# A change to a kernel

A Trainium2 kernel in raw Bass. Each change is traced through the code before it is run; then its result is given, and at the end why.

## The inputs

From the reference program:

~~~python
kernel_name = 'mk_dlrm_tower_d1_rec_r8_c8d6f2'
~~~

The reference program's inputs, by name, type and shape:

~~~text
r_gnn_feature: float32 [1024, 128]
ids: int32 [1024, 33]
tbl_0: float32 [1250, 128]
tbl_1: float32 [1000, 128]
tbl_2: float32 [125000, 128]
tbl_3: float32 [1250, 128]
tbl_4: float32 [1000, 128]
tbl_5: float32 [1250, 128]
tbl_6: float32 [1000, 128]
tbl_7: float32 [1000, 128]
tbl_8: float32 [12500, 128]
tbl_9: float32 [1000, 128]
tbl_10: float32 [1250, 128]
tbl_11: float32 [1000, 128]
tbl_12: float32 [1250, 128]
tbl_13: float32 [1250, 128]
tbl_14: float32 [1250, 128]
tbl_15: float32 [1000, 128]
tbl_16: float32 [1250, 128]
tbl_17: float32 [1250, 128]
tbl_18: float32 [12500, 128]
tbl_19: float32 [1000, 128]
tbl_20: float32 [1250, 128]
tbl_21: float32 [1000, 128]
tbl_22: float32 [1000, 128]
tbl_23: float32 [12500, 128]
tbl_24: float32 [1250, 128]
tbl_25: float32 [1250, 128]
tbl_26: float32 [12500, 128]
tbl_27: float32 [12500, 128]
tbl_28: float32 [1000, 128]
tbl_29: float32 [1000, 128]
tbl_30: float32 [1000, 128]
tbl_31: float32 [12500, 128]
tbl_32: float32 [12500, 128]
W_top1: float32 [384, 512]
b_top1: float32 [512]
W_top2: float32 [512, 256]
b_top2: float32 [256]
W_top3: float32 [256, 1]
L0_rec_attn_W: float32 [128, 128]
L0_rec_attn_b: float32 [128]
~~~

## The kernel

This version passes the check below.

~~~python
import concourse.bass as bass
from concourse import mybir
from contextlib import ExitStack
BATCH, FIELDS, DIM, GNN = 1024, 33, 128, 128
VOCAB = [1250, 1000, 125000, 1250, 1000, 1250, 1000, 1000, 12500, 1000, 1250, 1000, 1250, 1250, 1250, 1000, 1250,
         1250, 12500, 1000, 1250, 1000, 1000, 12500, 1250, 1250, 12500, 12500, 1000, 1000, 1000, 12500, 12500]
HIDDEN1, HIDDEN2 = 512, 256
def dlrm_tower_kernel(nc, gnn_t, ids, tables, w_top1, b_top1, w_top2, b_top2, w_top3, attn_w_t, attn_b, out):
    fp32, fp32r, int32, uint32 = mybir.dt.float32, mybir.dt.float32r, mybir.dt.int32, mybir.dt.uint32
    ALU, ACT, AX = mybir.AluOpType, mybir.ActivationFunctionType, mybir.AxisListType
    P = 128
    TILES = BATCH // P
    SHIFTS = (FIELDS - 1) // 2
    PAIRS = SHIFTS * FIELDS
    HALF = PAIRS // 2
    WRAPPED = FIELDS + SHIFTS
    GROUPS, QUADS = 4, P // 4
    ITERS = QUADS // 2
    ROWS = 2 * GROUPS
    UNITS = ROWS // 2
    FINAL = 16
    FSTEPS = P // FINAL
    CHUNK = FINAL // 2
    EVEN = FIELDS + 1
    PARTS = 3 * FIELDS
    TGROUPS = (FIELDS + 3) // 4
    SPLIT = UNITS - 1
    LOW_PART_STEPS = 3
    LOW_FIELDS = FIELDS // LOW_PART_STEPS
    STEP_SLOTS = 8
    U_WEIGHTS, U_FINAL, U_NEXT = 2, 3, 12
    U_LOOKUPS = 11
    GATHERS = FIELDS // U_LOOKUPS
    SPLIT = UNITS // 2
    FULL = UNITS - SPLIT
    LOW_PART_STEPS = 3
    LOW_FIELDS = FIELDS // LOW_PART_STEPS
    STEP_SLOTS = 6
    assert GATHERS * U_LOOKUPS == FIELDS and U_NEXT + 1 + LOW_PART_STEPS == ITERS and U_FINAL + FSTEPS < U_NEXT
    low_scratch = nc.dram_tensor("low_scratch", (BATCH, FIELDS, DIM), fp32).ap()
    raw_scratch = nc.dram_tensor("raw_scratch", (BATCH, FIELDS, DIM), fp32).ap()
    with ExitStack() as ctx:
        def sb(name, shape, dt=fp32):
            return ctx.enter_context(nc.sbuf_tensor(name, shape, dt))
        def sem(name):
            return ctx.enter_context(nc.semaphore(name))
        index = sb("index", [P, FIELDS], int32)
        rows = sb("rows", [P, FIELDS, DIM])
        low = sb("low", [P, 2, LOW_FIELDS, DIM])
        fields = sb("fields", [P, 2, P, WRAPPED])
        inner = sb("inner", [P, UNITS, 2, PAIRS])
        inner_high = sb("inner_high", [P, SPLIT, 2, PAIRS], fp32r)
        inner_low = sb("inner_low", [P, SPLIT, 2, PAIRS], fp32r)
        fm = sb("fm", [P, 2, GROUPS, PAIRS])
        gnn = sb("gnn", [P, BATCH])
        gnn_col = sb("gnn_col", [P, 2, GROUPS, QUADS])
        zeros = sb("zeros", [P, GROUPS])
        weights = sb("weights", [P, FIELDS * (WRAPPED + 1)])
        weight_parts = sb("weight_parts", [P, FIELDS, PARTS], fp32r)
        weights_t = sb("weights_t", [P, EVEN, P], fp32r)
        field_parts = sb("field_parts", [P, 2, CHUNK, DIM], fp32r)
        weighted = sb("weighted", [P, FINAL, FIELDS])
        attn_out = sb("attn_out", [P, BATCH])
        ident = sb("ident", [P, P])
        attn_w = sb("attn_w", [P, GNN])
        attn_w_high = sb("attn_w_high", [P, GNN], fp32r)
        attn_w_low = sb("attn_w_low", [P, GNN], fp32r)
        attn_bias = sb("attn_bias", [P, 1])
        w1 = sb("w1", [P, 3, HIDDEN1])
        w2 = sb("w2", [P, HIDDEN1 // P, HIDDEN2])
        w3 = sb("w3", [P, HIDDEN2 // P])
        b1 = sb("b1", [P, HIDDEN1 // P])
        b2 = sb("b2", [P, HIDDEN2 // P])
        neg_max = sb("neg_max", [P, 2])
        total = sb("total", [P, 2])
        result = sb("result", [1, BATCH])
        h1 = fields[:, :, :, :].rearrange("p a b f -> p (a b f)")[:, 0:4 * BATCH].rearrange("p (m b) -> p m b", m=4)
        h2 = rows[:, :, :].rearrange("p f d -> p (f d)")[:, 0:2 * BATCH].rearrange("p (m b) -> p m b", m=2)
        main_psum = ctx.enter_context(nc.psum_tensor("main_psum", [P, 2, 2, 512], fp32))
        scores_psum = ctx.enter_context(nc.psum_tensor("scores_psum", [P, 2, 512], fp32))
        side_psum = ctx.enter_context(nc.psum_tensor("side_psum", [P, 2, 512], fp32))
        index_loaded = sem("index_loaded")
        consts_loaded = sem("consts_loaded")
        tower_loaded = sem("tower_loaded")
        gathered = sem("gathered")
        first_gathered = [sem(f"first_gathered{third}") for third in range(LOW_PART_STEPS)]
        raw_stored = sem("raw_stored")
        low_stored = [sem(f"low_stored{half}") for half in range(2)]
        LOW_STORES = (2 * 16, 16)
        parts_loaded = [sem(f"parts_loaded{c}") for c in range(2)]
        last_parts_loaded = [sem(f"last_parts_loaded{c}") for c in range(STEP_SLOTS)]
        stored = sem("stored")
        ident_zeroed = sem("ident_zeroed")
        ident_made = sem("ident_made")
        buffers_cleared = sem("buffers_cleared")
        full_ready = sem("full_ready")
        staged = sem("staged")
        high_made = sem("high_made")
        split_ready = sem("split_ready")
        attn_w_split = sem("attn_w_split")
        main_done = sem("main_done")
        relu_done = sem("relu_done")
        gnn_col_cleared = sem("gnn_col_cleared")
        gnn_col_ready = sem("gnn_col_ready")
        scored = sem("scored")
        max_ready = sem("max_ready")
        neg_max_ready = sem("neg_max_ready")
        exp_done = sem("exp_done")
        softmax_step = sem("softmax_step")
        parts_ready = sem("parts_ready")
        weights_filled = sem("weights_filled")
        weights_copied = sem("weights_copied")
        final_filled = sem("final_filled")
        final_multiplied = sem("final_multiplied")
        final_summed = sem("final_summed")
        ONE = 1
        fields_filled = sem("fields_filled")
        fields_copied = sem("fields_copied")
        fields_wrapped = sem("fields_wrapped")
        low_masked = sem("low_masked")
        low_made = sem("low_made")
        w1_summed = sem("w1_summed")
        layer_filled = sem("layer_filled")
        layer_copied = sem("layer_copied")
        waits_passed = sem("waits_passed")
        SOFTMAX_STEPS = 4
        TOWER_COLUMNS = [slice(0, BATCH // 2), slice(BATCH // 2, BATCH - P), slice(BATCH - P, BATCH)]
        TOWER_JOBS = [(cols, layer, m) for cols in TOWER_COLUMNS
                      for layer, outputs in enumerate((HIDDEN1 // P, HIDDEN2 // P, 1)) for m in range(outputs)]
        TOWER_LAST = len(TOWER_JOBS) * 2 // 3
        TOWER_EARLY = HIDDEN1 // P
        step_banks = (side_psum, scores_psum)
        def last_slot(slot):
            if slot < 2:
                return field_parts[:, slot, :, :]
            buffer, at = ((inner_high, slot - 2) if slot < 4 else (inner_low, slot - 4))
            flat = buffer[:, :, :, :].rearrange("p u r q -> p (u r q)")
            return flat[:, CHUNK * DIM * at:CHUNK * DIM * (at + 1)].rearrange("p (b d) -> p b d", d=DIM)
        def wait(eng, semaphore, value):
            if not isinstance(value, int) or value > 0:
                eng.wait_ge(semaphore, value)
        def wait_apart(eng, *waits):
            for semaphore, value in waits:
                eng.wait_ge(semaphore, value)
                eng.sem_inc(waits_passed, 1)
        block = ctx.enter_context(nc.Block())
        @block.sync
        def _(sp):
            def load_index(T):
                sp.dma_start(index[:, :], ids[bass.ts(T, P), :]).then_inc(index_loaded, 16)
            def load_parts(T):
                wait_apart(sp, (raw_stored, 16 * (T + 1)),
                           *((low_stored[half], LOW_STORES[half] * (T + 1)) for half in range(2)))
                with sp.Fori(0, FSTEPS) as k:
                    sp.wait_ge(final_filled, FSTEPS * T + k + ONE)
                    for c in range(2):
                        for part, source in enumerate((raw_scratch, low_scratch, raw_scratch)):
                            src = source[bass.ds(P * T + FINAL * k + CHUNK * c, CHUNK), :, :]
                            dst = field_parts[part * FIELDS:(part + 1) * FIELDS, c, :, :].bitcast(fp32)
                            sp.dma_start(dst, src.rearrange("b j d -> j b d")).then_inc(parts_loaded[c], 16)
            def store_rows(T):
                if isinstance(T, int) and T == 0:
                    for landed in first_gathered:
                        sp.wait_ge(landed, 16 * LOW_FIELDS)
                else:
                    sp.wait_ge(gathered, 16 * FIELDS * T)
                sp.dma_start(raw_scratch[bass.ts(T, P), :, :], rows[:, :, :]).then_inc(raw_stored, 16)
                for third in range(LOW_PART_STEPS):
                    n = LOW_PART_STEPS * T + third
                    wait_apart(sp, (low_made, n + 1))
                    dst = low_scratch[bass.ts(T, P), LOW_FIELDS * third:LOW_FIELDS * (third + 1), :]
                    sp.dma_start(dst, low[:, third % 2, :, :]).then_inc(low_stored[third % 2], 16)
            def tile(T, has_prev, has_next):
                if has_next:
                    load_index(T + 1)
                if has_prev:
                    load_parts(T - 1)
                if has_next:
                    store_rows(T + 1)
            load_index(0)
            sp.dma_start(attn_w[:, :], attn_w_t).then_inc(consts_loaded, 16)
            sp.dma_start(attn_bias[:, :], attn_b).then_inc(consts_loaded, 16)
            sp.dma_start(gnn[:, :], gnn_t).then_inc(consts_loaded, 16)
            sp.dma_start(w1[:, :, :], w_top1.rearrange("(k p) n -> p k n", p=P)).then_inc(tower_loaded, 16)
            sp.dma_start(w2[:, :, :], w_top2.rearrange("(k p) n -> p k n", p=P)).then_inc(tower_loaded, 16)
            sp.dma_start(w3[:, :], w_top3).then_inc(tower_loaded, 16)
            sp.dma_start(b1[:, :], b_top1).then_inc(tower_loaded, 16)
            sp.dma_start(b2[:, :], b_top2).then_inc(tower_loaded, 16)
            store_rows(0)
            tile(0, False, True)
            with sp.Fori(1, TILES - 1) as T:
                tile(T, True, True)
            tile(TILES - 1, True, False)
            T = TILES - 1
            sp.wait_ge(raw_stored, 16 * TILES)
            for half in range(2):
                sp.wait_ge(low_stored[half], LOW_STORES[half] * TILES)
            sp.wait_ge(main_done, BATCH)
            sp.wait_ge(final_filled, FSTEPS * T + ONE)
            for chunk in range(2 * FSTEPS):
                slot = chunk % STEP_SLOTS
                if chunk >= STEP_SLOTS:
                    sp.wait_ge(final_filled, FSTEPS * T + (chunk - STEP_SLOTS) // 2 + 1 + ONE)
                for part, source in enumerate((raw_scratch, low_scratch, raw_scratch)):
                    src = source[P * T + CHUNK * chunk:P * T + CHUNK * (chunk + 1), :, :]
                    dst = last_slot(slot)[part * FIELDS:(part + 1) * FIELDS, :, :].bitcast(fp32)
                    sp.dma_start(dst, src.rearrange("b j d -> j b d")).then_inc(last_parts_loaded[slot], 16)
            sp.wait_ge(layer_copied, len(TOWER_JOBS))
            sp.dma_start(out.rearrange("b o -> o b"), result[:, :]).then_inc(stored, 16)
            sp.wait_ge(stored, 16)
        @block.gpsimd
        def _(pool):
            def gather(T, f):
                if f == 0:
                    wait(pool, index_loaded, 16 * (T + 1))
                    if not (isinstance(T, int) and T == 0):
                        wait_apart(pool, (fields_filled, TGROUPS * T), (raw_stored, 16 * T),
                                   (low_made, LOW_PART_STEPS * T))
                nc.gpsimd.indirect_dma_start(
                    out=rows[:, f, :], out_offset=None, in_=tables[f],
                    in_offset=bass.IndirectOffsetOnAxis(ap=index[:, f:f + 1], axis=0)).then_inc(
                        first_gathered[f // LOW_FIELDS] if isinstance(T, int) and T == 0 else gathered, 16)
            def set_column(T, u, s, first=False):
                t = 2 * u + s
                before = QUADS - 2 + s if first else t - 2
                if not first or not (isinstance(T, int) and T == 0):
                    wait_apart(pool, (scored, 2 * (ITERS * T + u) + s - 1))
                nc.gpsimd.tensor_copy(gnn_col[:, s, :, bass.ds(before, 1)].rearrange("p g o -> p (g o)"),
                                      zeros[:, :]).then_inc(gnn_col_cleared, 1)
                nc.gpsimd.tensor_copy(gnn_col[:, s, :, bass.ds(t, 1)].rearrange("p g o -> p (g o)"),
                                      gnn[:, bass.ts(T, P)].rearrange("p (g t) -> p g t", g=GROUPS)
                                      [:, :, bass.ds(t, 1)].rearrange("p g o -> p (g o)")).then_inc(gnn_col_ready, 1)
            def tile(T, has_next):
                for u in range(U_LOOKUPS):
                    for s in range(2):
                        set_column(T, u, s, u == 0)
                    if has_next:
                        for f in range(GATHERS * u, GATHERS * (u + 1)):
                            gather(T + 1, f)
                with pool.Fori(U_LOOKUPS, ITERS) as u:
                    for s in range(2):
                        set_column(T, u, s)
            for f in range(FIELDS):
                gather(0, f)
            nc.gpsimd.memset(ident[:, :], 0.0).then_inc(ident_zeroed, 1)
            nc.gpsimd.memset(zeros[:, :], 0.0)
            nc.gpsimd.memset(gnn_col[:, :, :, :], 0.0).then_inc(ident_zeroed, 1)
            pool.wait_ge(ident_zeroed, 2)
            nc.gpsimd.affine_select(out=ident[:, :], in_=ident[:, :], compare_op=ALU.not_equal, fill=1.0, base=0,
                                    pattern=[[-1, P]], channel_multiplier=1).then_inc(ident_made, 1)
            pool.wait_ge(consts_loaded, 48)
            tile(0, True)
            with pool.Fori(1, TILES - 1) as T:
                tile(T, True)
            tile(TILES - 1, False)
        @block.vector
        def _(dve):
            def wrap_fields(T):
                dve.wait_ge(fields_copied, TGROUPS * (T + 1))
                f = fields[:, bass.ds(T % 2, 1), :, :].rearrange("p o b f -> p (o b) f")
                nc.vector.tensor_copy(f[:, :, FIELDS:WRAPPED], f[:, :, 0:SHIFTS]).then_inc(fields_wrapped, 1)
                dve.wait_ge(fields_wrapped, T + 1)
            def product(T, u, n):
                t = 2 * u + n // 2
                it = ITERS * T + u
                if not (isinstance(it, int) and it == 0):
                    if n % 2 == 0:
                        dve.wait_ge(main_done, ROWS * (it - 1) + 2 * (n + 1))
                    else:
                        dve.wait_ge(split_ready, SPLIT * (it - 1) + n // 2 + 1)
                start = (T % 2) * (P * WRAPPED) + (GROUPS // 2 * (n % 2) * QUADS + t) * WRAPPED
                row = 2 * P * WRAPPED
                left = bass.AP(fields, start, [[row, P], [QUADS * WRAPPED, 2], [0, SHIFTS], [1, FIELDS]])
                right = bass.AP(fields, start + 1, [[row, P], [QUADS * WRAPPED, 2], [1, SHIFTS], [1, FIELDS]])
                nc.vector.tensor_tensor(inner[:, n, :, :].rearrange("p r (k i) -> p r k i", k=SHIFTS), left, right,
                                        ALU.mult).then_inc(staged if n % 2 else full_ready, 1)
            def remainder(T, u, n):
                it = ITERS * T + u
                dve.wait_ge(high_made, SPLIT * it + n // 2 + 1)
                nc.vector.tensor_tensor(inner_low[:, n // 2, :, :], inner[:, n, :, :],
                                        inner_high[:, n // 2, :, :].bitcast(fp32), ALU.subtract).then_inc(split_ready, 1)
            def iteration(T, u, after=None, between=(), first=None):
                steps = dict(enumerate(between))
                if first:
                    first()
                for n in range(UNITS):
                    if n % 2 == 0:
                        product(T, u, n)
                    else:
                        remainder(T, u, n)
                        if after:
                            product(*after, n)
                    if steps.get(n):
                        steps[n]()
            def make_low(T, third):
                n = LOW_PART_STEPS * T + third
                part = rows[:, LOW_FIELDS * third:LOW_FIELDS * (third + 1), :]
                to = low[:, third % 2, :, :]
                wait(dve, low_stored[third % 2], LOW_STORES[third % 2] * T + (16 if third == 2 else 0))
                nc.vector.tensor_scalar(to.bitcast(uint32), part.bitcast(uint32), 0xFFFFF000, None,
                                        ALU.bitwise_and).then_inc(low_masked, 1)
                dve.wait_ge(low_masked, n + 1)
                nc.vector.tensor_tensor(to, part, to, ALU.subtract).then_inc(low_made, 1)
            square = weights[:, 0:FIELDS * WRAPPED].rearrange("p (i j) -> p i j", j=WRAPPED)
            def softmax_max(T):
                dve.wait_ge(scored, QUADS * (T + 1))
                nc.vector.tensor_reduce(neg_max[:, 0:1], scores_psum[:, :, 0:HALF], AX.XY, ALU.max).then_inc(max_ready, 1)
                dve.wait_ge(max_ready, T + 1)
                nc.vector.tensor_scalar(neg_max[:, 1:2], neg_max[:, 0:1], -1.0, None, ALU.mult).then_inc(neg_max_ready, 1)
            def softmax_norm(T):
                dve.wait_ge(exp_done, T + 1)
                nc.vector.reciprocal(total[:, 1:2], total[:, 0:1]).then_inc(softmax_step, 1)
                dve.wait_ge(softmax_step, SOFTMAX_STEPS * T + 1)
                nc.vector.tensor_scalar(weights[:, 0:FIELDS * WRAPPED], weights[:, 0:FIELDS * WRAPPED], total[:, 1:2],
                                        100.0, ALU.mult, ALU.mult).then_inc(softmax_step, 1)
                dve.wait_ge(softmax_step, SOFTMAX_STEPS * T + 2)
                nc.vector.tensor_copy(square[:, SHIFTS + 1:FIELDS, 0:SHIFTS],
                                      square[:, SHIFTS + 1:FIELDS, FIELDS:WRAPPED]).then_inc(softmax_step, 1)
            def softmax_high(T):
                dve.wait_ge(softmax_step, SOFTMAX_STEPS * T + 3)
                nc.vector.tensor_copy(
                    weight_parts[:, :, 0:2 * FIELDS].rearrange("p i (c j) -> p i c j", c=2),
                    square[:, :, None, 0:FIELDS].to_broadcast([P, FIELDS, 2, FIELDS])).then_inc(softmax_step, 1)
            def softmax_low(T):
                dve.wait_ge(softmax_step, SOFTMAX_STEPS * T + 4)
                nc.vector.tensor_tensor(weight_parts[:, :, 2 * FIELDS:PARTS], square[:, :, 0:FIELDS],
                                        weight_parts[:, :, 0:FIELDS].bitcast(fp32), ALU.subtract).then_inc(parts_ready, 1)
            def final(T, k, banks=side_psum):
                step = FSTEPS * T + k
                dve.wait_ge(final_filled, step + 1 + ONE)
                dve.wait_ge(final_summed, step + ONE)
                f = fields[:, bass.ds(T % 2, 1), bass.ds(FINAL * k, FINAL), 0:FIELDS].rearrange(
                    "p o (c b) f -> p (o c) b f", c=2)
                nc.vector.tensor_tensor(
                    weighted[:, :, :].rearrange("p (c b) f -> p c b f", c=2),
                    banks[:, :, 0:CHUNK * EVEN].rearrange("p c (b f) -> p c b f", f=EVEN)[:, :, :, 0:FIELDS],
                    f, ALU.mult).then_inc(final_multiplied, 1)
                dve.wait_ge(final_multiplied, step + 1 + ONE)
                nc.vector.tensor_reduce(attn_out[:, bass.ds(P * T + FINAL * k, FINAL)], weighted[:, :, :], AX.X,
                                        ALU.add).then_inc(final_summed, 1)
            def tile(T, has_prev, has_next):
                iteration(T, 0, (T, 1))
                if has_prev:
                    iteration(T, 1, (T, 2), (lambda: softmax_max(T - 1), lambda: softmax_norm(T - 1),
                                             lambda: softmax_high(T - 1)))
                    iteration(T, 2, (T, 3), (lambda: softmax_low(T - 1),))
                else:
                    iteration(T, 1, (T, 2))
                    iteration(T, 2, (T, 3))
                iteration(T, U_FINAL, (T, U_FINAL + 1))
                iteration(T, U_FINAL + 1, (T, U_FINAL + 2))
                with dve.Fori(U_FINAL + 2, U_NEXT + 1) as u:
                    iteration(T, u, (T, u + 1), first=(lambda: final(T - 1, u - (U_FINAL + 2))) if has_prev else None)
                if has_prev:
                    wait_apart(dve, (weights_filled, TGROUPS * T))
                if has_next:
                    wait_apart(dve, (gathered, 16 * FIELDS * (T + 1)))
                for third in range(LOW_PART_STEPS):
                    u = U_NEXT + 1 + third
                    low_step = lambda: make_low(T + 1, third)
                    if u < ITERS - 1:
                        iteration(T, u, (T, u + 1), (low_step,) if has_next else ())
                    elif has_next:
                        iteration(T, u, (T + 1, 0), (lambda: wrap_fields(T + 1), None, low_step))
                    else:
                        iteration(T, u)
            dve.sem_inc(final_multiplied, ONE)
            dve.sem_inc(final_summed, ONE)
            nc.vector.memset(weights[:, :], 0.0)
            nc.vector.memset(weights_t[:, :, :].bitcast(fp32), 0.0).then_inc(buffers_cleared, 1)
            dve.wait_ge(consts_loaded, 48)
            nc.vector.tensor_copy(attn_w_high[:, :], attn_w[:, :]).then_inc(attn_w_split, 1)
            dve.wait_ge(attn_w_split, 1)
            nc.vector.tensor_tensor(attn_w_low[:, :], attn_w[:, :], attn_w_high[:, :].bitcast(fp32),
                                    ALU.subtract).then_inc(attn_w_split, 1)
            dve.wait_ge(tower_loaded, 80)
            nc.vector.tensor_tensor(w1[:, 0, :], w1[:, 0, :], w1[:, 2, :], ALU.add).then_inc(w1_summed, 1)
            for third in range(LOW_PART_STEPS):
                dve.wait_ge(first_gathered[third], 16 * LOW_FIELDS)
                if third == LOW_PART_STEPS - 1:
                    wrap_fields(0)
                    for n in (1, 3):
                        product(0, 0, n)
                make_low(0, third)
            tile(0, False, True)
            with dve.Fori(1, TILES - 1) as T:
                tile(T, True, True)
            tile(TILES - 1, True, False)
            softmax_max(TILES - 1)
            softmax_norm(TILES - 1)
            softmax_high(TILES - 1)
            softmax_low(TILES - 1)
            for k in range(FSTEPS):
                final(TILES - 1, k, step_banks[k % 2])
        @block.scalar
        def _(act):
            def relu(T, u, b):
                n = P * T + ROWS * u + b
                s, g = b // GROUPS, b % GROUPS
                act.wait_ge(main_done, n + 1)
                if g == 0:
                    wait(act, scored, 2 * (ITERS * T + u) + s - 1)
                nc.scalar.activation(fm[:, s, g, :].rearrange("p (c h) -> p c h", c=2), main_psum[:, b % 2, :, 0:HALF],
                                     ACT.Relu, bias=attn_bias[:, 0:1]).then_inc(relu_done, 1)
            def exponentials(T):
                act.wait_ge(neg_max_ready, T + 1)
                at = weights[:, :].rearrange("p (i w) -> p w i", w=WRAPPED + 1)[:, 1:1 + SHIFTS, :]
                nc.scalar.activation(at.rearrange("p (c k) i -> p c k i", c=2),
                                     scores_psum[:, :, 0:HALF].rearrange("p c (k i) -> p c k i", i=FIELDS),
                                     ACT.Exp, bias=neg_max[:, 1:2], accum_out=total[:, 0:1]).then_inc(exp_done, 1)
            def copy_weights(T, m):
                n = min(4, FIELDS - 4 * m)
                act.wait_ge(weights_filled, TGROUPS * T + m + 1)
                nc.scalar.activation(weights_t[0:PARTS, 4 * m:4 * m + n, :],
                                     side_psum[0:PARTS, m % 2, 0:n * P].rearrange("p (i b) -> p i b", b=P),
                                     ACT.Copy).then_inc(weights_copied, 1)
            def copy_fields(T, m):
                n = min(4, FIELDS - 4 * m)
                act.wait_ge(fields_filled, TGROUPS * T + m + 1)
                f = fields[:, bass.ds(T % 2, 1), :, 4 * m:4 * m + n].rearrange("p o b f -> p f (o b)")
                nc.scalar.activation(f, side_psum[:, m % 2, 0:n * P].rearrange("p (f b) -> p f b", b=P),
                                     ACT.Copy).then_inc(fields_copied, 1)
            def high(T, u, n):
                it = ITERS * T + u
                act.wait_ge(staged, SPLIT * it + n // 2 + 1)
                if not (isinstance(it, int) and it == 0):
                    act.wait_ge(main_done, ROWS * (it - 1) + 2 * (n + 1))
                nc.scalar.activation(inner_high[:, n // 2, :, :], inner[:, n, :, :], ACT.Copy).then_inc(high_made, 1)
            def iteration(T, u, after=None, also=None):
                for b in range(ROWS):
                    relu(T, u, b)
                    if after and b % 4 == 3:
                        high(*after, b // 2)
                    if also:
                        also(b)
                if also:
                    also(ROWS)
            def tile(T, has_prev, has_next):
                def after_scores(b):
                    if b == GROUPS:
                        exponentials(T - 1)
                iteration(T, 0, (T, 1), after_scores if has_prev else None)
                iteration(T, 1, (T, 2))
                iteration(T, U_WEIGHTS, (T, U_WEIGHTS + 1), (lambda m: copy_weights(T - 1, m)) if has_prev else None)
                with act.Fori(U_FINAL, U_NEXT) as u:
                    iteration(T, u, (T, u + 1))
                if has_prev:
                    act.wait_ge(final_multiplied, FSTEPS * T + ONE)
                iteration(T, U_NEXT, (T, U_NEXT + 1), (lambda m: copy_fields(T + 1, m)) if has_next else None)
                with act.Fori(U_NEXT + 1, ITERS - 1) as u:
                    iteration(T, u, (T, u + 1))
                iteration(T, ITERS - 1, (T + 1, 0) if has_next else None)
            def tower(job):
                cols, layer, m = TOWER_JOBS[job]
                width = cols.stop - cols.start
                act.wait_ge(layer_filled, job + 1)
                if layer == 2:
                    nc.scalar.activation(result[0:1, cols], main_psum[0:1, job % 2, 0, 0:width],
                                         ACT.Copy).then_inc(layer_copied, 1)
                else:
                    to, bias = ((h1, b1), (h2, b2))[layer]
                    nc.scalar.activation(to[:, m, cols], main_psum[:, job % 2, 0, 0:width], ACT.Relu,
                                         bias=bias[:, m:m + 1]).then_inc(layer_copied, 1)
            for m in range(TGROUPS):
                copy_fields(0, m)
            act.wait_ge(consts_loaded, 48)
            act.wait_ge(buffers_cleared, 1)
            for n in (1, 3):
                high(0, 0, n)
            tile(0, False, True)
            with act.Fori(1, TILES - 1) as T:
                tile(T, True, True)
            tile(TILES - 1, True, False)
            exponentials(TILES - 1)
            act.wait_ge(tower_loaded, 80)
            for job in range(TOWER_EARLY):
                tower(job)
            for m in range(TGROUPS):
                copy_weights(TILES - 1, m)
            for job in range(TOWER_EARLY, len(TOWER_JOBS)):
                tower(job)
        @block.tensor
        def _(pe):
            def main(T, u, b):
                n = P * T + ROWS * u + b
                unit, row = b // 2, b % 2
                if row == 0:
                    it = ITERS * T + u
                    if unit % 2 == 0:
                        pe.wait_ge(full_ready, FULL * it + unit // 2 + 1)
                    else:
                        pe.wait_ge(split_ready, SPLIT * it + unit // 2 + 1)
                wait(pe, relu_done, n - 1)
                for c in range(2):
                    half = slice(c * HALF, (c + 1) * HALF)
                    if unit % 2 == 0:
                        passes = [(attn_w, inner[:, unit, row, half])]
                    else:
                        high, low_ = inner_high[:, unit // 2, row, half], inner_low[:, unit // 2, row, half]
                        passes = [(attn_w_high, high), (attn_w_low, high), (attn_w_high, low_)]
                    for i, (w, x) in enumerate(passes):
                        last = nc.tensor.matmul(main_psum[:, b % 2, c, 0:HALF], w[:, :], x, start=i == 0,
                                                stop=i == len(passes) - 1)
                last.then_inc(main_done, 1)
            def score(T, u, s, start=False, stop=False):
                q = 2 * (ITERS * T + u) + s
                pe.wait_ge(relu_done, GROUPS * (q + 1))
                pe.wait_ge(gnn_col_ready, q + 1)
                if start:
                    wait(pe, exp_done, T)
                for c in range(2):
                    for g in range(GROUPS):
                        last = nc.tensor.matmul(scores_psum[QUADS * g:QUADS * (g + 1), c, 0:HALF], gnn_col[:, s, g, :],
                                                fm[:, s, g, c * HALF:(c + 1) * HALF], start=start, stop=stop)
                last.then_inc(scored, 1)
            def transpose_weights(T, m):
                if m == 0:
                    pe.wait_ge(parts_ready, T + 1)
                    pe.wait_ge(fields_copied, TGROUPS * (TILES if isinstance(T, int) else T + 2))
                elif m >= 2:
                    pe.wait_ge(weights_copied, TGROUPS * T + m - 1)
                for i in range(4 * m, min(4 * m + 4, FIELDS)):
                    last = nc.tensor.transpose(side_psum[0:PARTS, m % 2, (i - 4 * m) * P:(i - 4 * m + 1) * P],
                                               weight_parts[:, i, :].bitcast(fp32), ident[:, :])
                last.then_inc(weights_filled, 1)
            def transpose_fields(T, m):
                if m == 0:
                    if not (isinstance(T, int) and T == 0):
                        pe.wait_ge(gathered, 16 * FIELDS * T)
                    if not (isinstance(T, int) and T <= 1):
                        pe.wait_ge(final_multiplied, FSTEPS * (T - 1) + ONE)
                    else:
                        wait(pe, fields_copied, TGROUPS * T)
                elif m >= 2:
                    pe.wait_ge(fields_copied, TGROUPS * T + m - 1)
                for f in range(4 * m, min(4 * m + 4, FIELDS)):
                    if isinstance(T, int) and T == 0 and f % LOW_FIELDS == 0:
                        pe.wait_ge(first_gathered[f // LOW_FIELDS], 16 * LOW_FIELDS)
                    last = nc.tensor.transpose(side_psum[:, m % 2, (f - 4 * m) * P:(f - 4 * m + 1) * P],
                                               rows[:, f, :], ident[:, :])
                last.then_inc(fields_filled, 1)
            def final(T, k, c):
                step = FSTEPS * T + k
                if c == 0:
                    pe.wait_ge(weights_copied, TGROUPS * (T + 1))
                    pe.wait_ge(final_multiplied, step + ONE)
                pe.wait_ge(parts_loaded[c], 48 * (step + 1))
                for b in range(CHUNK):
                    at = weights_t[0:PARTS, :, bass.ds(FINAL * k + CHUNK * c + b, 1)].rearrange("p i o -> p (i o)")
                    last = nc.tensor.matmul(side_psum[:, c, EVEN * b:EVEN * (b + 1)],
                                            field_parts[0:PARTS, c, b, :], at, start=True, stop=True)
                if c == 1:
                    last.then_inc(final_filled, 1)
            def last_final(k):
                step = FSTEPS * (TILES - 1) + k
                pe.wait_ge(final_multiplied, step - 1 + ONE)
                for c in range(2):
                    chunk = 2 * k + c
                    pe.wait_ge(last_parts_loaded[chunk % STEP_SLOTS], 48 * (chunk // STEP_SLOTS + 1))
                    for b in range(CHUNK):
                        last = nc.tensor.matmul(step_banks[k % 2][:, c, EVEN * b:EVEN * (b + 1)],
                                                last_slot(chunk % STEP_SLOTS)[0:PARTS, b, :],
                                                weights_t[0:PARTS, :, CHUNK * chunk + b], start=True, stop=True)
                last.then_inc(final_filled, 1)
            def iteration(T, u, before=None, also=None, step=None):
                for b in range(ROWS):
                    main(T, u, b)
                    if b == 1 and before:
                        score(*before, 1, stop=isinstance(u, int) and u == 0)
                    if b == GROUPS + 1:
                        score(T, u, 0, start=isinstance(u, int) and u == 0)
                    if also:
                        also(b)
                    if b % GROUPS == GROUPS - 1 and step is not None:
                        final(T - 1, step, b // GROUPS)
                if also:
                    also(ROWS)
            def tile(T, has_prev, has_next):
                iteration(T, 0, (T - 1, ITERS - 1) if has_prev else None)
                iteration(T, 1, (T, 0))
                iteration(T, U_WEIGHTS, (T, U_WEIGHTS - 1), (lambda m: transpose_weights(T - 1, m)) if has_prev else None)
                with pe.Fori(U_FINAL, U_FINAL + FSTEPS) as u:
                    iteration(T, u, (T, u - 1), step=u - U_FINAL if has_prev else None)
                for u in range(U_FINAL + FSTEPS, U_NEXT):
                    iteration(T, u, (T, u - 1))
                iteration(T, U_NEXT, (T, U_NEXT - 1), (lambda m: transpose_fields(T + 1, m)) if has_next else None)
                with pe.Fori(U_NEXT + 1, ITERS) as u:
                    iteration(T, u, (T, u - 1))
            pe.sem_inc(final_filled, ONE)
            pe.wait_ge(ident_made, 1)
            for m in range(TGROUPS):
                transpose_fields(0, m)
            pe.wait_ge(consts_loaded, 48)
            pe.wait_ge(attn_w_split, 2)
            tile(0, False, True)
            with pe.Fori(1, TILES - 1) as T:
                tile(T, True, True)
            tile(TILES - 1, True, False)
            score(TILES - 1, ITERS - 1, 1, stop=True)
            def tower(job):
                cols, layer, m = TOWER_JOBS[job]
                if layer == 0:
                    terms = [(w1[:, 0, m * P:(m + 1) * P], gnn[:, cols]), (w1[:, 1, m * P:(m + 1) * P], attn_out[:, cols])]
                elif layer == 1:
                    terms = [(w2[:, k, m * P:(m + 1) * P], h1[:, k, cols]) for k in range(HIDDEN1 // P)]
                else:
                    terms = [(w3[:, k:k + 1], h2[:, k, cols]) for k in range(HIDDEN2 // P)]
                if layer > 0 and m == 0:
                    pe.wait_ge(layer_copied, job)
                else:
                    wait(pe, layer_copied, job - 1)
                outputs = 1 if layer == 2 else P
                for i, (w, x) in enumerate(terms):
                    last = nc.tensor.matmul(main_psum[0:outputs, job % 2, 0, 0:cols.stop - cols.start], w, x,
                                            start=i == 0, stop=i == len(terms) - 1)
                last.then_inc(layer_filled, 1)
            pe.wait_ge(tower_loaded, 80)
            pe.wait_ge(w1_summed, 1)
            pe.wait_ge(relu_done, BATCH)
            pe.wait_ge(final_summed, FSTEPS * (TILES - 1) + ONE)
            for job in range(TOWER_EARLY):
                tower(job)
            for m in range(TGROUPS):
                transpose_weights(TILES - 1, m)
            pe.wait_ge(weights_copied, TGROUPS * TILES)
            job = TOWER_EARLY
            for k in range(FSTEPS):
                last_final(k)
                if job < TOWER_LAST:
                    tower(job)
                    job += 1
            for job in range(job, TOWER_LAST):
                tower(job)
            pe.wait_ge(final_summed, FSTEPS * TILES + ONE)
            for job in range(TOWER_LAST, len(TOWER_JOBS)):
                tower(job)
def kernel(**inputs):
    import numpy as np
    import concourse.bacc as bacc
    from concourse.bass_utils import run_bass_kernel_spmd
    nc = bacc.Bacc("TRN2", target_bir_lowering=False, num_devices=1)
    arrays = {}
    def dram(name, array):
        array = np.ascontiguousarray(array)
        arrays[name] = array
        return nc.dram_tensor(name, array.shape, mybir.dt.from_np(array.dtype), kind="ExternalInput").ap()
    def columns(vector):
        return np.asarray(vector).reshape(-1, 128).T
    out = nc.dram_tensor("out", (BATCH, 1), mybir.dt.float32, kind="ExternalOutput").ap()
    dlrm_tower_kernel(
        nc,
        gnn_t=dram("gnn_t", np.asarray(inputs["r_gnn_feature"]).T),
        ids=dram("ids", inputs["ids"]),
        tables=[dram(f"tbl_{f}", inputs[f"tbl_{f}"]) for f in range(FIELDS)],
        w_top1=dram("w_top1", inputs["W_top1"]),
        b_top1=dram("b_top1", columns(inputs["b_top1"])),
        w_top2=dram("w_top2", inputs["W_top2"]),
        b_top2=dram("b_top2", columns(inputs["b_top2"])),
        w_top3=dram("w_top3", columns(inputs["W_top3"])),
        attn_w_t=dram("attn_w_t", np.asarray(inputs["L0_rec_attn_W"]).T),
        attn_b=dram("attn_b", np.asarray(inputs["L0_rec_attn_b"]).reshape(-1, 1)),
        out=out)
    got = run_bass_kernel_spmd(nc, [arrays], core_ids=[0])
    return got.results[0]["out"]
~~~

## The check

Each version is built for the chip and then run in the instruction-level simulator with its race detector on. The run must end, and the outputs must be finite and agree with the reference within bounds. A version can fail by a data race, a semaphore race, a deadlock, NaN or inf, wrong values, a read of memory that it has not written, or a refusal by the build. The simulator fills memory that was never written with NaN and refuses most reads of bytes that still belong to an earlier tile.

## Change 1, to the kernel above

~~~diff
--- before.py
+++ after.py
@@ -30,6 +30,7 @@
     STEP_SLOTS = 8
     U_WEIGHTS, U_FINAL, U_NEXT = 2, 3, 12
     U_LOOKUPS = 11
+    FINAL_AFTER = (5, 7)
     GATHERS = FIELDS // U_LOOKUPS
     SPLIT = UNITS // 2
     FULL = UNITS - SPLIT
@@ -195,7 +196,7 @@
             sp.wait_ge(raw_stored, 16 * TILES)
             for half in range(2):
                 sp.wait_ge(low_stored[half], LOW_STORES[half] * TILES)
-            sp.wait_ge(main_done, BATCH)
+            sp.wait_ge(main_done, 2 * BATCH)
             sp.wait_ge(final_filled, FSTEPS * T + ONE)
             for chunk in range(2 * FSTEPS):
                 slot = chunk % STEP_SLOTS
@@ -265,7 +266,7 @@
                 it = ITERS * T + u
                 if not (isinstance(it, int) and it == 0):
                     if n % 2 == 0:
-                        dve.wait_ge(main_done, ROWS * (it - 1) + 2 * (n + 1))
+                        dve.wait_ge(main_done, 2 * (ROWS * (it - 1) + 2 * (n + 1)))
                     else:
                         dve.wait_ge(split_ready, SPLIT * (it - 1) + n // 2 + 1)
                 start = (T % 2) * (P * WRAPPED) + (GROUPS // 2 * (n % 2) * QUADS + t) * WRAPPED
@@ -397,11 +398,12 @@
             def relu(T, u, b):
                 n = P * T + ROWS * u + b
                 s, g = b // GROUPS, b % GROUPS
-                act.wait_ge(main_done, n + 1)
                 if g == 0:
                     wait(act, scored, 2 * (ITERS * T + u) + s - 1)
-                nc.scalar.activation(fm[:, s, g, :].rearrange("p (c h) -> p c h", c=2), main_psum[:, b % 2, :, 0:HALF],
-                                     ACT.Relu, bias=attn_bias[:, 0:1]).then_inc(relu_done, 1)
+                for c in range(2):
+                    act.wait_ge(main_done, 2 * n + c + 1)
+                    nc.scalar.activation(fm[:, s, g, c * HALF:(c + 1) * HALF], main_psum[:, b % 2, c, 0:HALF],
+                                         ACT.Relu, bias=attn_bias[:, 0:1]).then_inc(relu_done, 1)
             def exponentials(T):
                 act.wait_ge(neg_max_ready, T + 1)
                 at = weights[:, :].rearrange("p (i w) -> p w i", w=WRAPPED + 1)[:, 1:1 + SHIFTS, :]
@@ -424,7 +426,7 @@
                 it = ITERS * T + u
                 act.wait_ge(staged, SPLIT * it + n // 2 + 1)
                 if not (isinstance(it, int) and it == 0):
-                    act.wait_ge(main_done, ROWS * (it - 1) + 2 * (n + 1))
+                    act.wait_ge(main_done, 2 * (ROWS * (it - 1) + 2 * (n + 1)))
                 nc.scalar.activation(inner_high[:, n // 2, :, :], inner[:, n, :, :], ACT.Copy).then_inc(high_made, 1)
             def iteration(T, u, after=None, also=None):
                 for b in range(ROWS):
@@ -490,8 +492,8 @@
                         pe.wait_ge(full_ready, FULL * it + unit // 2 + 1)
                     else:
                         pe.wait_ge(split_ready, SPLIT * it + unit // 2 + 1)
-                wait(pe, relu_done, n - 1)
                 for c in range(2):
+                    wait(pe, relu_done, 2 * (n - 2) + c + 1)
                     half = slice(c * HALF, (c + 1) * HALF)
                     if unit % 2 == 0:
                         passes = [(attn_w, inner[:, unit, row, half])]
@@ -501,10 +503,10 @@
                     for i, (w, x) in enumerate(passes):
                         last = nc.tensor.matmul(main_psum[:, b % 2, c, 0:HALF], w[:, :], x, start=i == 0,
                                                 stop=i == len(passes) - 1)
-                last.then_inc(main_done, 1)
+                    last.then_inc(main_done, 1)
             def score(T, u, s, start=False, stop=False):
                 q = 2 * (ITERS * T + u) + s
-                pe.wait_ge(relu_done, GROUPS * (q + 1))
+                pe.wait_ge(relu_done, 2 * GROUPS * (q + 1))
                 pe.wait_ge(gnn_col_ready, q + 1)
                 if start:
                     wait(pe, exp_done, T)
@@ -571,8 +573,8 @@
                         score(T, u, 0, start=isinstance(u, int) and u == 0)
                     if also:
                         also(b)
-                    if b % GROUPS == GROUPS - 1 and step is not None:
-                        final(T - 1, step, b // GROUPS)
+                    if b in FINAL_AFTER and step is not None:
+                        final(T - 1, step, FINAL_AFTER.index(b))
                 if also:
                     also(ROWS)
             def tile(T, has_prev, has_next):
@@ -616,7 +618,7 @@
                 last.then_inc(layer_filled, 1)
             pe.wait_ge(tower_loaded, 80)
             pe.wait_ge(w1_summed, 1)
-            pe.wait_ge(relu_done, BATCH)
+            pe.wait_ge(relu_done, 2 * BATCH)
             pe.wait_ge(final_summed, FSTEPS * (TILES - 1) + ONE)
             for job in range(TOWER_EARLY):
                 tower(job)
~~~

### Trace

1. The diff, in order.
 - `FINAL_AFTER = (5, 7)`: new constant, in place of "after b = 3 and b = 7".
 - SP: the wait on `main_done` becomes `2 * BATCH`.
 - DVE `product`: the `main_done` threshold for even n is doubled.
 - ACT `relu`: the `scored` wait moves to the front; the one activation becomes two, over `c`, each with its own `main_done` wait and `relu_done` increment. It touches `fm` and the `main_psum` banks (b % 2, c).
 - ACT `high`: the `main_done` threshold is doubled.
 - PE `main`: the `relu_done` wait moves into the c loop as `2 * (n - 2) + c + 1`, and `main_done` is incremented once per c.
 - PE `score`: the `relu_done` threshold is doubled.
 - PE `iteration`: `final` c=0 runs after b=5 and c=1 after b=7.
 - PE tail: the `relu_done` wait becomes `2 * BATCH`.

2. Units of `main_done`. `last.then_inc(main_done, 1)` is now inside `for c`, so row n contributes increments 2n+1 (c=0) and 2n+2 (c=1). Only PE increments it; the Trainium skill's TensorE page states that MATMULs start and complete in program order, so the value names exactly which half has landed. The last row, n=1023, brings it to 2048 = `2 * BATCH`.

3. Readers of `main_done`. Is any old-unit reader left? A search of the code finds SP's final wait, `product`, `high` and `relu`. All four are in the diff. `product` for even n, it=1, n=0: 2*(0+2)=4, rows 0 and 1 complete, which is unit 0. At n=2: 2*6=12, rows 0..5, which covers unit 2 (rows 4,5). `high` at n=1, it=1: 2*4=8, rows 0..3, unit 1; n=3: 16, all eight rows. Last iteration it=127, n=2: 2*(8*126+6)=2028, through row 1013, unit 2 of iteration 126. None is left behind.

4. Readers of `relu_done`. `relu` adds two per row, c=0 then c=1, from ACT alone, whose queue the skill calls strict FIFO. The readers are `main`, `score` and the tail, all altered. `score` for q=0: 8, which is four rows times two halves; q=1: 16; q=255: 2048. The tail's 2048 equals the final total.

5. Is the PSUM bank reuse still closed? `main_psum` is [P, 2, 2, 512] fp32, so (b % 2, c) selects one 2 KiB bank, and 264 columns fit.
 - n=0: the values are -3 and -2; n=1: -1 and 0. `wait` skips them, and these banks have no earlier reader.
 - n=2, c=0: waits 1, which is the read of row 0, half 0, from the same bank. c=1: waits 2, the other half.
 - n=500: c=0 waits 997 = 2*498+1; c=1 waits 998.
 - n=1023, c=1: 2*1021+2=2044, row 1021 half 1.
 The increment is on the activation itself, so it signals completion. PE may now write bank (0,1) while ACT reads bank (0,0); these are separate banks, and the skill's PSUM page says different banks run clean. No collision.

6. The ACT side of the same banks: `act.wait_ge(main_done, 2 * n + c + 1)` for n=0 gives 1 and 2; for n=1023 gives 2047 and 2048. Each half is read after its own last pass, including the three-pass odd units, since `last` is the third pass there.

7. Is `fm` overwritten while `score` reads it? The `scored` wait at g == 0 comes before the first write of slot s. For it=0 it is -1 or 0 and is skipped. For it=1, s=0 it is 1: score (0, s=0) done. s=1 gives 2: score (0, s=1) done. Groups 1..3 follow on the same queue. The two activations write `c * HALF:(c + 1) * HALF`, columns 0..263 and 264..527, disjoint and together all 528. `score` reads the same slices. The new output and input patterns are 2-D fp32 with an SBUF per-partition bias, which ACT may use.

8. Can waiting for `scored` first make a cycle? relu(it, 4) needs `scored` 2*it, posted by `score(*before, 1)` after main b=1; that needs all of the previous iteration's relus, 16*it. relu(it, 0) needs 2*it-1, posted after b=5 of the previous iteration. All precede on PE. `score(T, u, 0)` after b=5 needs relu rows 0..3, and mains 0..3 are already issued. On ACT, `high` after relu 3 cannot hold back rows 0..3. main b=5 needs row 3's relu, 2*(n-2)+2, again already reachable.

9. The exp loop: at u=0, `score` s=0 waits `exp_done` T, and ACT runs `exponentials` after relu 4. relu 4 needs main 4, issued before. DVE reaches `softmax_max` after product(T,1,0), threshold 2*(8*it0+2), rows 0 and 1 of iteration 0. That is met, so no cycle appears.

10. `FINAL_AFTER`: indices 5→0 and 7→1, so c still goes 0 then 1 and `final_filled` still fires once, at c=1. Step k=0 runs at u=3: c=0 waits `weights_copied` and `final_multiplied` at step+1, then `parts_loaded[0]`. It now comes after `score`, on PE's own queue. Does a later c=0 starve DVE? DVE takes final k at u=5+k; PE's step k at u=3+k needs DVE's final k-1 at the start of u=4+k. To get there DVE needs `high_made` for iteration 3+k, and those `high` calls sit in ACT's iteration 2+k, behind rows PE has issued already. Inside its loop, SP's `load_parts` needs `final_filled` of step k-1 only. Open ring, no cycle.

11. `side_psum` under `final`: transposes run at u=2 and u=12 and steps at u=3..10, so the bank owners keep their order; the bank write still waits on DVE's read through `final_multiplied`.

12. Tail: SP reuses `inner_high` and `inner_low` after `main_done` 2048, when every main has completed; the tower reuses `main_psum` after `relu_done` 2048, and `layer_copied` guards it afterwards. `scores_psum` is reached by odd `last_final` steps after `weights_copied`, which ACT posts after `exponentials`. Semaphore values peak at 2048, under the 3696 that `gathered` already reaches. Loop expressions stay affine in T and u.

13. Weighing: every counter whose unit changed has all its readers rescaled, and values agree at first, middle and last trips. The riskiest access is PE's write of `main_psum[b % 2, c]` while ACT still works on the other half, closed by `wait(pe, relu_done, 2 * (n - 2) + c + 1)`. The forecast is a pass.

Verdict before the run: it passes the check (chance of passing: 93 in 100).

### Result

The version passed the check.

## Why change 1 passed

A near version failed with a data race:

~~~text
RaceCondition: Single-core race (core 0)
WRITE(inner_high) without proper synchronization with prior op READ(inner_high) which is DVE instruction #962, but this WRITE is only synchronized with DVE instructions through #959. The current op is SDMA packets on HWDGE queue of SP (qSPDynamicHW) engines 0,1,2,3,4,5,6,7,8,9,10 (#390 on engine 0).
Prior Instruction I-2504 : DVE TensorTensor wait:S[high_made]>=R[DVE_tmp_2501] out=[dt.float32r@inner_low_set:[[2112, 128], [1, 1056]]] in=[dt.float32@inner_set+1056:[[4224, 128], [1, 1056]], dt.float32@inner_high_set:[[2112, 128], [1, 1056]]] op=AluOpType.subtract  update:S[split_ready]++1
[cut]
~~~

From that version to this one:

~~~diff
--- before.py
+++ after.py
@@ -31,4 +31,5 @@
     U_WEIGHTS, U_FINAL, U_NEXT = 2, 3, 12
     U_LOOKUPS = 11
+    FINAL_AFTER = (5, 7)
     GATHERS = FIELDS // U_LOOKUPS
     SPLIT = UNITS // 2
@@ -196,5 +197,5 @@
             for half in range(2):
                 sp.wait_ge(low_stored[half], LOW_STORES[half] * TILES)
-            sp.wait_ge(main_done, BATCH)
+            sp.wait_ge(main_done, 2 * BATCH)
             sp.wait_ge(final_filled, FSTEPS * T + ONE)
             for chunk in range(2 * FSTEPS):
@@ -573,6 +574,6 @@
                     if also:
                         also(b)
-                    if b % GROUPS == GROUPS - 1 and step is not None:
-                        final(T - 1, step, b // GROUPS)
+                    if b in FINAL_AFTER and step is not None:
+                        final(T - 1, step, FINAL_AFTER.index(b))
                 if also:
                     also(ROWS)
~~~

The change doubles the count of `main_done`: PE now adds one per half row, so the total is 2 * BATCH = 2048. Every reader must be rescaled. The easiest to miss is on SP, far from the loop: `sp.wait_ge(main_done, 2 * BATCH)`. It guards the last tile's loads, because `last_slot` places slots 2 to 5 in `inner_high` and `inner_low`.

The near version still had `sp.wait_ge(main_done, BATCH)`. With two increments per row, 1024 is met after row 511, half way through the batch. SP's other waits there, on the stores and on `final_filled`, do not cover the last iterations' `remainder` on DVE. The message shows exactly this: an SP DMA write of `inner_high` against a DVE subtract that reads `inner_high` and increments `split_ready`, with the write synchronized with DVE only through #959 while the read is #962.

At 2048 all `main` rows are complete. The odd units' mains waited on `split_ready`, which the `remainder` instructions post, so the last DVE reads precede the DMA. The rule comes from the code's own counts; the race is from the message. The near version also lacked `FINAL_AFTER`, which moves only when `final` c=0 is issued and has no part in that message.

On a chip. No chip run of this version is shown, and a pass in the simulator leaves that open.

The trace in hindsight. The forecast was right. Steps 2, 3 and 12 decide it: the new total 2048, the four readers of `main_done`, and SP's reuse of `inner_high` and `inner_low` after it. Step 12 names the buffer but not the DVE reader that the message shows; that reader is ordered through `split_ready` and `main`.

Step 9 holds at "threshold 2*(8*it0+2), rows 0 and 1 of iteration 0": `product(T, 1, 0)` is n=0 of iteration 1, where it - 1 is iteration 0 of tile T, 2*(8*(16*T)+2) = 2*(128T+2), so the count agrees. 

The pass settles, for the simulator, the cycle doubts of steps 8 to 10.

To carry over. When a change makes a semaphore count finer, recompute every wait on it, including a one-off wait on another queue that guards the reuse of a buffer after the loop, against the new total.
